# A change to a kernel

A Trainium2 kernel in raw Bass. Each change is traced through the code before it is run; then its result is given, and at the end why.

## The inputs

From the reference program:

~~~python
kernel_name = 'mk_hybrid_d1_jaxref_r8_ae2a3a'
~~~

The reference program's inputs, by name, type and shape:

~~~text
L0_attn_a_inputs: float32 [1, 1024, 512]
L0_attn_a_conv_w: float32 [3, 512, 384]
L0_attn_a_conv_b: float32 [384]
L0_attn_a_wq: float32 [128, 16, 64]
L0_attn_a_bq: float32 [16, 64]
L0_attn_a_wk: float32 [128, 16, 64]
L0_attn_a_bk: float32 [16, 64]
L0_attn_a_wv: float32 [128, 16, 64]
L0_attn_a_bv: float32 [16, 64]
L0_attn_a_wo: float32 [16, 64, 128]
L0_attn_a_bo: float32 [128]
L0_attn_a_proj_w: float32 [128, 512]
L0_attn_a_proj_b: float32 [512]
L0_attn_b_q_w: float32 [512, 512]
L0_attn_b_q_b: float32 [512]
L0_attn_b_k_w: float32 [128, 512]
L0_attn_b_k_b: float32 [128]
L0_attn_b_v_w: float32 [128, 512]
L0_attn_b_v_b: float32 [128]
L0_attn_b_o_w: float32 [512, 512]
L0_attn_b_o_b: float32 [512]
L0_ffn_A: float32 [64, 16, 512]
L0_ffn_B: float32 [64, 512, 16]
L0_ffn_Wr: float32 [64, 512]
~~~

## The kernel

This version passes the check below. Parts that the changes do not touch are left out, as marked.

~~~python
from contextlib import ExitStack
import concourse.bass as bass
from concourse import mybir
F32 = mybir.dt.float32
F32R = mybir.dt.float32r
BF16 = mybir.dt.bfloat16
ALU = mybir.AluOpType
ACT = mybir.ActivationFunctionType
AX_X = mybir.AxisListType.X
P = 128
HALF = 512
EPS = 1e-5
# ... lines 13 to 19 left out
class Core:
    def __init__(self, nc, ctx, T, D):
# ... lines 22 to 27 left out
        self.raw = ctx.enter_context(nc.sbuf_tensor("raw", [P, 8448], F32))
# ... lines 29 to 38 left out
class Chain:
    def __init__(self, engine, semaphore):
        self.engine, self.semaphore, self.count = engine, semaphore, 0
    def link(self, instruction):
        self.count += 1
        instruction.then_inc(self.semaphore, 1)
        self.engine.wait_ge(self.semaphore, self.count)
class LayerNorm:
# ... lines 47 to 72 left out
    def vector_stats(self, dve, chain, tiles, x_loaded=None):
        for i in tiles:
            if x_loaded is not None:
                dve.wait_ge(x_loaded[i], 16)
            dve.bn_stats(self.stats[:, i, :], self.core.x[:, i, :]).then_inc(chain.semaphore, 1)
            chain.count += 1
        dve.wait_ge(chain.semaphore, chain.count)
# ... lines 80 to 86 left out
    def vector_rstd(self, dve, chain, tiles):
        a, b = tiles[0], tiles[-1] + 1
        dve.wait_ge(self.std_ready, b // 4)
        chain.link(dve.reciprocal(self.rstd[:, a:b], self.std[:, a:b]))
    def vector_all(self, dve, chain, between, x_loaded=None):
        self.vector_stats(dve, chain, range(0, 4), x_loaded)
        self.vector_rstd(dve, chain, range(0, 4))
        for i in range(4):
            self.vector_xn(dve, i)
        self.vector_stats(dve, chain, range(4, 8), x_loaded)
        for i in range(4):
            self.vector_lo(dve, i)
        between()
        self.vector_rstd(dve, chain, range(4, 8))
        self.vector_xn(dve, 4)
        self.vector_xn(dve, 5)
        for i in range(4, 8):
            self.vector_lo(dve, i)
            if i + 2 < 8:
                self.vector_xn(dve, i + 2)
    def vector_xn(self, dve, i):
        if i >= 2:
            dve.wait_ge(self.turned, i - 1)
        dve.tensor_scalar(self.xn[:, i % 2, :], self.core.x[:, i, :], self.mv[:, i, 0:1],
                          self.rstd[:, i:i + 1], ALU.subtract, ALU.mult).then_inc(self.xn_ready, 1)
# ... lines 112 to 123 left out
    def scalar_hi(self, act, i):
        act.wait_ge(self.turned, i + 1)
        act.copy(self.part(self.hi, i), self.turned_view(i)).then_inc(self.hi_ready, 1)
def phase_conv(core, scope, qkvT, wa, d):
    nc, tiles, dk = core.nc, core.tiles, core.dk
    sb = lambda name, shape, dt: scope.enter_context(nc.sbuf_tensor(name, shape, dt))
# ... lines 130 to 135 left out
    banks = [scope.enter_context(nc.psum_tensor(f"c_turn{i}", [P, HALF], F32)) for i in range(4)]
    conv_ps = [scope.enter_context(nc.psum_tensor(f"c_conv{i}", [P, HALF], F32)) for i in range(4)]
    ln = LayerNorm(core, scope, "c", 1, banks)
# ... lines 139 to 142 left out
    consts_ready = core.sem("consts_ready")
# ... lines 144 to 158 left out
    with nc.Block() as block:
# ... lines 160 to 174 left out
        def _(pool):
            pool.memset(core.ident[:, :], 0.0).then_inc(ident_zeroed, 1)
            pool.memset(core.eps[:, :], EPS).then_inc(consts_ready, 1)
            pool.wait_ge(ident_zeroed, 1)
            pool.affine_select(out=core.ident[:, :], in_=core.ident[:, :], compare_op=ALU.not_equal, fill=1.0,
                               base=0, pattern=[[-1, P]], channel_multiplier=1).then_inc(consts_ready, 1)
            for part in (ln.hi, ln.lo):
# ... lines 182 to 193 left out
        def _(dve):
            chain = Chain(dve, chain_sem)
            ln.vector_all(dve, chain, lambda: None, x_loaded)
# ... lines 197 to 208 left out
        def _(act):
            for i in range(1, tiles, 2):
                act.dma_start(core.x[:, i, :], x_dram[i]).then_inc(x_loaded[i], 16)
            act.wait_ge(consts_ready, 2)
            for s in range(TAPS):
                act.wait_ge(conv_loaded[s], 16)
                for k in range(dk):
                    act.copy(conv_hi[:, s, k, :], conv_raw[:, s, k, :]).then_inc(conv_hi_ready, 1)
                if s == 0:
                    ln.scalar_std(act, range(0, 4))
                    for i in range(0, 4):
                        ln.scalar_hi(act, i)
            ln.scalar_std(act, range(4, 8))
            for i in range(4, tiles):
                ln.scalar_hi(act, i)
# ... lines 224 to 230 left out
        def _(pe):
            pe.wait_ge(consts_ready, 2)
            for i in range(5):
                ln.tensor_turn(pe, i)
            for u, (h, m) in enumerate(units):
# ... lines 236 to 238 left out
                for s in range(TAPS):
                    pe.wait_ge(ln.lo_ready, (4, 4, 5)[s] if h == 0 else tiles)
                    for k in range(dk):
                        pe.wait_ge(conv_lo_ready, s * dk + k + 1)
                        w = slice(m * P, (m + 1) * P)
                        last = parts_matmul(pe, conv_ps[u % 4][:, :],
                                            (conv_hi[:, s, k, w], conv_lo[:, s, k, w]),
                                            ln.columns(k, h * HALF + s - 1, HALF),
                                            start=(s == 0 and k == 0), stop=(s == TAPS - 1 and k == dk - 1))
                last.then_inc(convolved, 1)
                if u == 0:
                    for i in range(5, tiles):
                        ln.tensor_turn(pe, i)
    return
def phase_block_attention(core, scope, qkvT, wa, d, ffn_raw_loaded):
    nc, tiles = core.nc, core.tiles
    sb = lambda name, shape, dt: scope.enter_context(nc.sbuf_tensor(name, shape, dt))
    ps = lambda name: scope.enter_context(nc.psum_tensor(name, [P, HALF], F32))
# ... lines 257 to 311 left out
    with nc.Block() as block:
# ... lines 313 to 318 left out
        def _(pool):
            count = [0]
            def link(instruction):
                count[0] += 1
                instruction.then_inc(const_chain, 1)
                pool.wait_ge(const_chain, count[0])
# ... lines 325 to 337 left out
            for n in range(G):
                pool.wait_ge(inv_ready, n + 1)
                p = prob[:, n % 3, :].rearrange("p (j k) -> p j k", k=P)
                pool.tensor_tensor(p, p, bcast(row_inv[:, n, :], P), ALU.mult).then_inc(prob_ready, 1)
        @block.tensor
        def _(pe):
# ... lines 344 to 362 left out
            def score(n):
                c, g = n // 4, n % 4
                bank = S_ps[n % 2]
                if n < 2:
                    pe.wait_ge(v_ready, 2 * tiles)
                    pe.wait_ge(consts, 5)
                else:
                    pe.wait_ge(exp_ready, n - 1)
                pe.wait_ge(q_ready, 2 * (2 * c + g // 2 + 1))
                pe.wait_ge(k_ready, 2 * c + g // 2 + 1)
                pe.matmul(bank[:, :], ident16[:, :], mask[:, :, :].rearrange("p j k -> p (j k)"),
                          start=True, stop=True, skip_group_check=True)
                for j in range(4):
                    b, head = pair(j)
                    t = slice((2 * g + b) * P, (2 * g + b + 1) * P)
                    last = pe.matmul(bank[:, j * P:(j + 1) * P], q_pad[:, c % 2, head, t], kT[:, c % 2, t],
                                     start=False, stop=True, skip_group_check=True)
                last.then_inc(scored, 1)
# ... lines 381 to 387 left out
            def mix(n):
                c, g = n // 4, n % 4
                pe.wait_ge(probT_ready, n + 1)
                if n >= 1:
                    pe.wait_ge(oT_lo_ready, n)
                for j in range(4):
                    b, head = pair(j)
                    e = (2 * c + head) * 64
                    last = pe.matmul(O_ps[64 * head:64 * head + 64, b * P:(b + 1) * P], V[:, 2 * g + b, e:e + 64],
                                     probT[:, n % 2, j * P:(j + 1) * P], start=True, stop=True,
                                     skip_group_check=True)
                last.then_inc(mixed, 1)
# ... lines 400 to 407 left out
            for n in range(G + LAG_O + 1):
                if n < G:
                    score(n)
# ... lines 411 to 414 left out
                if LAG_O <= n < G + LAG_O:
                    mix(n - LAG_O)
# ... lines 417 to 428 left out
        def _(act):
# ... lines 430 to 444 left out
            def turned_out(n):
# ... lines 446 to 448 left out
                act.copy(probT[:, n % 2, :], T_ps[:, :]).then_inc(probT_ready, 1)
            def mixed_out(n):
# ... lines 451 to 454 left out
                act.copy(oT_hi[:, g // 2, (g % 2) * 256:(g % 2) * 256 + 256], O_ps[:, 0:256]).then_inc(oT_hi_ready, 1)
# ... lines 456 to 471 left out
        def _(dve):
            def q_out(c, h):
# ... lines 474 to 477 left out
                for head in range(2):
                    r = slice(64 * head, 64 * head + 64)
                    dve.tensor_scalar(q_pad[r, c % 2, head, h * HALF:(h + 1) * HALF], q_bank(c, h)[r, :],
                                      core.bias_cols[r, 3 + c:4 + c], 0.125, ALU.add, ALU.mult).then_inc(q_ready, 1)
            def maximum(n):
                dve.wait_ge(scored, n + 1)
                dve.tensor_reduce(neg_max[:, n, :], S_ps[n % 2][:, :].rearrange("p (j k) -> p j k", k=P),
                                  AX_X, ALU.max, negate=True).then_inc(max_ready, 1)
# ... lines 486 to 503 left out
            for n in range(G + LAG_O + 1):
                if n < G:
                    maximum(n)
# ... lines 507 to 520 left out
                dve.wait_ge(expanded, i + 1)
                bank = (*S_ps, *proj_ps)[i % 4]
                dve.tensor_tensor(core.x[:, i, :], bank[:, :], core.x[:, i, :], ALU.add).then_inc(residual, 1)
            dve.wait_ge(residual, tiles)
RAW_WR, RAW_A, RAW_B = 0, 256, 4352
def load_ffn_weights(core, sp, d, loaded, pieces=(0, 1, 2)):
    places = ((RAW_WR, "WrT", 64), (RAW_A, "AT", 1024), (RAW_B, "Bm", 512))
    for s in pieces:
        at, name, n = places[s]
        chunks = d[name].shape[0] // P
        sp.dma_start(core.raw[:, at:at + chunks * n].rearrange("p (k n) -> p k n", n=n),
                     d[name].rearrange("(k p) n -> p k n", p=P)).then_inc(loaded[s], 16)
def phase_ffn(core, scope, name, loaded, after_split=None, store=None):
    nc, tiles, dk = core.nc, core.tiles, core.dk
    sb = lambda what, shape, dt: scope.enter_context(nc.sbuf_tensor(f"{name}_{what}", shape, dt))
    ps = lambda what: scope.enter_context(nc.psum_tensor(f"{name}_{what}", [P, HALF], F32))
# ... lines 537 to 542 stand in the diff
    spread_f = sb("spread_f", [P, C, P], F32)
    spread = sb("spread", [P, C, P], F32R)
    scoreT = sb("scoreT", [K, HALF], F32)
    score = sb("score", [P, 4, K], F32)
    rest = sb("rest", [P, 4, K], F32)
    top = sb("top", [P, 4, 16], F32)
    gate = sb("gate", [P, 4, K], F32)
    chosen = sb("chosen", [P, 4, K], F32)
# ... lines 551 to 557 stand in the diff
    acc = [ps(f"acc{i}") for i in range(4)]
    up_ps = [ps(f"up{i}") for i in range(2)]
    spread_ps = ps("spread_ps")
    aux = ps("aux")
    ln = LayerNorm(core, scope, name, 0, acc)
    w_hi, w_lo = sem("w_hi"), sem("w_lo")
    spread_chain, spread_built, spread_ready = sem("spread_chain"), sem("spread_built"), sem("spread_ready")
    routed, scoreT_ready, score_turned = sem("routed"), sem("scoreT_ready"), sem("score_turned")
    shifted, expd, gate_ready, gate_turned = sem("shifted"), sem("expd"), sem("gate_ready"), sem("gate_turned")
    gateT_hi_ready, gateT_ready = sem("gateT_hi"), sem("gateT_ready")
    up_done, h_ready, spread_done = sem("up_done"), sem("h_ready"), sem("spread_done")
    hg_ready, hg_hi_ready, hg_lo_ready = sem("hg_ready"), sem("hg_hi_ready"), sem("hg_lo_ready")
    down_done, residual, chain_sem = sem("down_done"), sem("residual"), sem("chain")
    wr_raw = core.raw[:, RAW_WR:RAW_A].rearrange("p (k n) -> p k n", k=dk)
    a_raw = core.raw[:, RAW_A:RAW_B].rearrange("p (k n) -> p k n", k=dk)
    b_raw = core.raw[:, RAW_B:RAW_B + 4096].rearrange("p (c n) -> p c n", c=C)
    pieces = [(wr_raw, wr_hi[:, :, 0:K], wr_lo[:, :, 0:K], 0), (wr_raw, wr_hi[:, :, K:], wr_lo[:, :, K:], 0)]
    for c in range(C):
        cols = slice(c * P, (c + 1) * P)
        pieces.append((a_raw[:, :, cols], a_hi[:, :, cols], a_lo[:, :, cols], 1))
        pieces.append((b_raw[:, c, :], b_hi[:, c, :], b_lo[:, c, :], 2))
    A_AT = lambda c: 2 + 2 * c + 1
    B_AT = lambda c: 2 + 2 * c + 2
    with nc.Block() as block:
        @block.sync
        def _(sp):
            if after_split is not None:
                sp.wait_ge(w_lo, len(pieces))
# ... lines 586 to 593 left out
        def _(pool):
            def split_lo(n):
                raw, hi, lo, _ = pieces[n]
# ... lines 597 to 607 left out
            for n in range(3, len(pieces)):
                split_lo(n)
        @block.vector
        def _(dve):
            chain = Chain(dve, chain_sem)
            def split_hi(n):
                raw, hi, lo, load = pieces[n]
                dve.wait_ge(loaded[load], 16)
                dve.tensor_copy(hi, raw).then_inc(w_hi, 1)
            def top16(half):
                dve.wait_ge(score_turned, half + 1)
                chain.link(dve.tensor_copy(score[:, :, :], aux[:, 0:4 * K].rearrange("p (i k) -> p i k", k=K)))
                for i in range(4):
                    last = dve.max(top[:, i, 0:8], score[:, i, :])
                chain.link(last)
                for i in range(4):
                    last = dve.match_replace(out=rest[:, i, :], in_to_replace=top[:, i, 0:8],
                                             in_values=score[:, i, :], imm_value=-3e38)
                chain.link(last)
                for i in range(4):
                    last = dve.max(top[:, i, 8:16], rest[:, i, :])
                chain.link(last)
# ... lines 630 to 632 left out
                chain.link(last)
                dve.tensor_tensor(gate[:, :, :], score[:, :, :], bcast(top[:, :, 0], K), ALU.subtract)\
                   .then_inc(shifted, 1)
                chain.link(dve.tensor_tensor(chosen[:, :, :], rest[:, :, :], score[:, :, :], ALU.not_equal))
                dve.wait_ge(expd, half + 1)
                chain.link(dve.tensor_tensor(gate[:, :, :], gate[:, :, :], chosen[:, :, :], ALU.mult))
                chain.link(dve.tensor_reduce(total[:, 0:4], gate[:, :, :], AX_X, ALU.add))
                chain.link(dve.reciprocal(total[:, 4:8], total[:, 0:4]))
                for r in range(2):
                    dve.scalar_tensor_tensor(out=gate2[:, :, r, :], in0=gate[:, :, :], scalar=2.0,
                                             in1=bcast(total[:, 4:8], K), op0=ALU.mult, op1=ALU.mult)\
                       .then_inc(gate_ready, 1)
            def gateT_lo(half):
                dve.wait_ge(gateT_hi_ready, half + 1)
                g = gateT[K:2 * K, half, :]
                dve.tensor_tensor(g, aux[K:2 * K, :], g.bitcast(F32), ALU.subtract).then_inc(gateT_ready, 1)
            def scale(u):
                dve.wait_ge(h_ready, u + 1)
# ... lines 651 to 670 stand in the diff
                if u == 3:
                    top16(1)
                    gateT_lo(1)
                if u % C == C - 1:
                    half = u // C
                    dve.wait_ge(down_done, u + 1)
                    for i in range(4 * half, 4 * half + 4):
                        dve.tensor_tensor(core.x[:, i, :], acc[i % 4][:, :], core.x[:, i, :], ALU.add)\
                           .then_inc(residual, 1)
            dve.wait_ge(residual, tiles)
        @block.scalar
        def _(act):
            def scoreT_out(half):
                act.wait_ge(routed, half + 1)
                if half:
                    act.wait_ge(score_turned, half)
                act.copy(scoreT[:, :], aux[0:K, :]).then_inc(scoreT_ready, 1)
            def exponent(half):
                act.wait_ge(shifted, half + 1)
                act.activation(gate[:, :, :], gate[:, :, :], ACT.Exp).then_inc(expd, 1)
            def gateT_hi(half):
                act.wait_ge(gate_turned, half + 1)
# ... lines 693 to 701 stand in the diff
                    act.wait_ge(down_done, u - 1)
                act.copy(hg_hi[:, u % 2, :], hg[:, u % 2, :]).then_inc(hg_hi_ready, 1)
            ln.scalar_std(act, range(0, 4))
            for i in range(0, 4):
                ln.scalar_hi(act, i)
            ln.scalar_std(act, range(4, 8))
            scoreT_out(0)
# ... lines 709 to 721 stand in the diff
                    exponent(1)
                    gateT_hi(1)
        @block.tensor
        def _(pe):
            def route(half):
                pe.wait_ge(ln.lo_ready, 4 * half + 4)
                pe.wait_ge(w_lo, 2)
                if half:
                    pe.wait_ge(gateT_ready, half)
                for k in range(dk):
                    last = parts_matmul(pe, aux[:, :], (wr_hi[:, k, :], wr_lo[:, k, :]),
                                        ln.columns(k, half * HALF, HALF), start=(k == 0), stop=(k == dk - 1))
                last.then_inc(routed, 1)
            def turn_scores(half):
                pe.wait_ge(scoreT_ready, half + 1)
# ... lines 737 to 745 left out
            def up(u):
                half, c = u // C, u % C
                pe.wait_ge(ln.lo_ready, 4 * half + 4)
                if half == 0:
                    pe.wait_ge(w_lo, A_AT(c))
                if u >= 2:
                    pe.wait_ge(h_ready, u - 1)
                cols = slice(c * P, (c + 1) * P)
                for k in range(dk):
                    last = parts_matmul(pe, up_ps[u % 2][:, :], (a_hi[:, k, cols], a_lo[:, k, cols]),
                                        ln.columns(k, half * HALF, HALF), start=(k == 0), stop=(k == dk - 1))
                last.then_inc(up_done, 1)
            def spread_gates(u):
                half, c = u // C, u % C
                pe.wait_ge(gateT_ready, half + 1)
                if u >= 1:
                    pe.wait_ge(hg_ready, u)
                pe.matmul(spread_ps[:, :], spread[:, c, :], gateT[:, half, :], start=True, stop=True)\
                  .then_inc(spread_done, 1)
            def down(u):
                half, c = u // C, u % C
                pe.wait_ge(hg_lo_ready, u + 1)
                if half == 0:
                    pe.wait_ge(w_lo, B_AT(c))
                for i in range(4):
                    t = slice(i * P, (i + 1) * P)
                    if c == 0 and half:
                        pe.wait_ge(residual, i + 1)
                    last = parts_matmul(pe, acc[i][:, :], (hg_hi[:, u % 2, t], hg_lo[:, u % 2, t]),
                                        (b_hi[:, c, :], b_lo[:, c, :]), start=(c == 0), stop=(c == C - 1))
                last.then_inc(down_done, 1)
            for i in range(4):
                ln.tensor_turn(pe, i)
            route(0)
            up(0)
# ... lines 781 to 794 stand in the diff
                if u == 2:
                    turn_scores(1)
                if u == 3:
                    turn_gates(1)
RAW_Q, RAW_K, RAW_V, RAW_O = 0, 2048, 2560, 6400
HEADS, GROUPS, DH = 32, 8, 16
PER = HEADS // GROUPS
OPERAND = 96
def load_gqa_weights(core, sp, d, loaded):
    for s, (at, name, n) in enumerate(((RAW_K, "kwT", 128), (RAW_V, "vwT", 128), (RAW_Q, "qwT", 512),
                                       (RAW_O, "owT", 512))):
        sp.dma_start(core.raw[:, at:at + core.dk * n].rearrange("p (k n) -> p k n", n=n),
                     d[name].rearrange("(k p) n -> p k n", p=P)).then_inc(loaded[s], 16)
def phase_gqa_projections(core, scope, b, loaded):
    nc, tiles, dk = core.nc, core.tiles, core.dk
    sb = lambda what, shape, dt: scope.enter_context(nc.sbuf_tensor(f"p_{what}", shape, dt))
    ps = lambda what: scope.enter_context(nc.psum_tensor(f"p_{what}", [P, HALF], F32))
# ... lines 812 to 817 left out
    ln = LayerNorm(core, scope, "p", 0, turn_ps)
# ... lines 819 to 821 left out
    zeroed, chain_sem = sem("zeroed"), sem("chain")
    b["consts_ready"] = sem("consts_ready")
    b["k_loaded"] = sem("k_loaded")
    raw = lambda at, n: core.raw[:, at:at + dk * n].rearrange("p (k n) -> p k n", n=n)
    pieces = [(raw(RAW_K, P), 0), (raw(RAW_V, P), 1)]
    pieces += [(raw(RAW_Q, 512)[:, :, m * P:(m + 1) * P], 2) for m in range(4)]
    units = [(w, h) for w in range(6) for h in range(2)]
    bias = lambda w: core.bias_cols[:, (24, 25, 20, 21, 22, 23)[w]:(24, 25, 20, 21, 22, 23)[w] + 1]
    def target(w, h, part):
        t = slice(h * HALF, (h + 1) * HALF)
        return (kT_hi, kT_lo)[part][:, t] if w == 0 else b["qT"][part][:, w - 2, t]
    with nc.Block() as block:
        @block.sync
        def _(sp):
            sp.wait_ge(lo_ready, 2)
            for g in range(GROUPS):
                for r in range(4):
                    src = (kT_hi, kT_lo)[r % 2][DH * g:DH * (g + 1), :].bitcast(F32)
                    sp.dma_start(b["k_op"][DH * r:DH * (r + 1), g, :].bitcast(F32), src).then_inc(b["k_loaded"], 16)
# ... lines 841 to 858 stand in the diff
            def split_hi(n):
                piece, load = pieces[n]
                dve.wait_ge(loaded[load], 16)
                dve.tensor_copy(w_hi[:, n, :, :], piece).then_inc(w_hi_ready, 1)
# ... lines 863 to 869 stand in the diff
                    dve.wait_ge(v_turned, h + 1)
                    dve.tensor_copy(b["v"][:, 4 * h:4 * h + 4, :, 0:DH],
                                    v_ps[:, :].rearrange("p (i g e) -> p i g e", i=4, g=GROUPS)).then_inc(v_ready, 1)
                    continue
                dve.wait_ge(hi_ready, u + 1)
                dve.scalar_tensor_tensor(out=target(w, h, 1), in0=out_ps[u % 3][:, :], scalar=bias(w),
                                         in1=target(w, h, 0).bitcast(F32), op0=ALU.add, op1=ALU.subtract)\
                   .then_inc(lo_ready, 1)
                n += 1
            dve.wait_ge(lo_ready, n)
            dve.wait_ge(v_ready, 2)
        @block.scalar
        def _(act):
            ln.scalar_std(act, range(0, 4))
            for i in range(4):
                ln.scalar_hi(act, i)
            ln.scalar_std(act, range(4, 8))
            for i in range(4, 8):
                ln.scalar_hi(act, i)
# ... lines 889 to 893 left out
        def _(pe):
# ... lines 895 to 902 left out
            for i in range(4):
                ln.tensor_turn(pe, i)
            pe.wait_ge(w_lo_ready, 2)
            for u, (w, h) in enumerate(units):
                if u == 1:
                    for i in range(4, 8):
                        ln.tensor_turn(pe, i)
                pe.wait_ge(ln.lo_ready, 4 * h + 4)
# ... lines 911 to 917 left out
                for k in range(dk):
                    last = parts_matmul(pe, out_ps[u % 3][:, :], (w_hi[:, w, k, :], w_lo[:, w, k, :]),
                                        ln.columns(k, h * HALF, HALF), start=(k == 0), stop=(k == dk - 1))
# ... lines 921 to 923 left out
def phase_gqa_core(core, scope, b, d, ffn_loaded, ob_row):
    nc, tiles = core.nc, core.tiles
    sb = lambda what, shape, dt: scope.enter_context(nc.sbuf_tensor(f"g_{what}", shape, dt))
    sem = lambda what: core.sem(f"g_{what}")
    STAGES, UNITS = 2 * GROUPS, tiles
    SCALE = 0.25 * LN2
    q_op = sb("q_op", [OPERAND, 2, 2, PER, HALF], F32R)
    prob = sb("prob", [P, 2, PER, HALF], F32)
    neg_max = sb("neg_max", [P, 2, 16], F32)
    maxT_hi, maxT_lo = (sb(f"maxT_{s}", [16, 2, P], F32R) for s in ("hi", "lo"))
    mixT = sb("mixT", [P, HALF], F32)
    den_inv = sb("den_inv", [P, 16], F32)
    S_ps = [scope.enter_context(nc.psum_tensor(f"g_S{i}", [P, 2 * HALF], F32)) for i in range(2)]
    E_ps = [scope.enter_context(nc.psum_tensor(f"g_E{i}", [P, HALF], F32)) for i in range(2)]
    mix_ps = scope.enter_context(nc.psum_tensor("g_mix", [P, HALF], F32))
    turn_ps = scope.enter_context(nc.psum_tensor("g_turn", [P, HALF], F32))
    q_loaded = [sem(f"q_loaded{s}") for s in range(2)]
    m_loaded = [sem(f"m_loaded{s}") for s in range(2)]
    rows_zeroed, scored, max_ready = sem("rows_zeroed"), sem("scored"), sem("max_ready")
    max_turned, maxT_ready, maxT_hi_ready = sem("max_turned"), sem("maxT_ready"), sem("maxT_hi_ready")
# ... lines 944 to 951 stand in the diff
            def load_queries(g):
                slot = g % 2
                if g >= 2:
                    sp.wait_ge(keyed, PER * UNITS * 2 * (g - 1))
                for j in range(PER):
                    head = PER * g + j
                    rows = slice(DH * (head % 8), DH * (head % 8) + DH)
                    for r in range(4):
                        src = b["qT"][r // 2][rows, head // 8, :].bitcast(F32).rearrange("d (h t) -> d h t", h=2)
                        sp.dma_start(q_op[DH * r:DH * (r + 1), slot, :, j, :].bitcast(F32), src)\
                          .then_inc(q_loaded[slot], 16)
                if g >= 2:
                    sp.dma_start(q_op[64:66, slot].bitcast(F32), q_op[66:68, slot].bitcast(F32))\
                      .then_inc(q_loaded[slot], 16)
            def load_maxima(n):
                slot, half = n // 2 % 2, n % 2
                sp.wait_ge(maxT_ready, n + 1)
                for r, part in enumerate((maxT_hi, maxT_lo)):
                    sp.dma_start(q_op[64 + r:65 + r, slot, half, :, :].bitcast(F32).rearrange("p j t -> p (j t)"),
                                 part[:, n % 2, :].bitcast(F32)).then_inc(m_loaded[n % 2], 16)
            load_queries(0)
            sp.dma_start(ob_row[:, :], d["bias_rows"][0:1, 1536:2048].broadcast_to([P, HALF])).then_inc(ob_loaded, 16)
            load_queries(1)
# ... lines 975 to 982 stand in the diff
            pool.wait_ge(rows_zeroed, 1)
            pool.wait_ge(ob_loaded, 16)
            for i in range(tiles):
                pool.tensor_tensor(core.x[:, i, :], core.x[:, i, :], ob_row[:, :], ALU.add).then_inc(x_biased, 1)
            pool.wait_ge(x_biased, tiles)
        @block.tensor
        def _(pe):
            def score(n, t):
                g, half, i, j = n // 2, n % 2, t // PER, t % PER
                s = 16 * n + t
                if t == 0:
                    slot_loads = [16 * (16 + (1 if k >= 2 else 0)) for k in range(GROUPS)]
                    pe.wait_ge(q_loaded[g % 2], sum(slot_loads[g % 2:g + 1:2]))
                if s == 0:
                    pe.wait_ge(rows_zeroed, 1)
                if s >= 2:
                    pe.wait_ge(max_ready, s - 1)
                for h in range(2):
                    last = pe.matmul(S_ps[s % 2][:, h * HALF:(h + 1) * HALF],
                                     q_op[:, g % 2, half, j, i * P:(i + 1) * P],
                                     b["k_op"][:, g, h * HALF:(h + 1) * HALF], start=True, stop=True)
                last.then_inc(scored, 1)
            def key_scores(n, u, j):
                g, half = n // 2, n % 2
                e = PER * (UNITS * n + u) + j
                if u == 0 and j == 0:
                    pe.wait_ge(m_loaded[n % 2], 32 * (n // 2 + 1))
                if e >= 2:
                    pe.wait_ge(exp_ready, e - 1)
                pe.matmul(E_ps[e % 2][:, :], b["k_op"][:, g, u * P:(u + 1) * P], q_op[:, g % 2, half, j, :],
                          start=True, stop=True).then_inc(keyed, 1)
            def mix(k):
                n, u = k // UNITS, k % UNITS
                pe.wait_ge(exp_ready, PER * (k + 1))
                if u == 0 and n >= 1:
                    pe.wait_ge(mixT_ready, n)
                for j in range(PER):
                    last = pe.matmul(mix_ps[32 * j:32 * j + 32, :], b["v"][:, u, n // 2, :], prob[:, k % 2, j, :],
                                     start=(u == 0), stop=(u == UNITS - 1), skip_group_check=True)
# ... lines 1022 to 1062 stand in the diff
            for n in range(STAGES):
                for u in range(UNITS):
                    for j in range(PER):
                        k = UNITS * n + u
                        e = PER * k + j
                        act.wait_ge(keyed, e + 1)
                        if k >= 2 and j == 0:
                            act.wait_ge(mixed, k - 1)
                        act.activation(prob[:, k % 2, j, :], E_ps[e % 2][:, :], ACT.Exp, scale=SCALE)\
                           .then_inc(exp_ready, 1)
                    if u == 0 and n >= 1:
                        act.wait_ge(mixed, UNITS * n)
                        if n >= 2:
                            act.wait_ge(mix_turned, n - 1)
                        act.copy(mixT[:, :], mix_ps[:, :]).then_inc(mixT_ready, 1)
            act.wait_ge(mixed, UNITS * STAGES)
            act.wait_ge(mix_turned, STAGES - 1)
            act.copy(mixT[:, :], mix_ps[:, :]).then_inc(mixT_ready, 1)
        @block.vector
        def _(dve):
            def maximum(n, t):
                i, j = t // PER, t % PER
                s = 16 * n + t
                dve.wait_ge(scored, s + 1)
                if t == 0 and n >= 2:
                    dve.wait_ge(max_turned, n - 1)
                dve.tensor_reduce(neg_max[:, n % 2, 4 * j + i:4 * j + i + 1], S_ps[s % 2][:, :], AX_X, ALU.max,
                                  negate=True).then_inc(max_ready, 1)
            def maxima_out(n):
                dve.wait_ge(max_turned, n + 1)
                if n >= 2:
                    dve.wait_ge(m_loaded[n % 2], 32 * (n // 2))
                hi, lo = maxT_hi[:, n % 2, :], maxT_lo[:, n % 2, :]
                dve.tensor_copy(hi, turn_ps[0:16, 0:P]).then_inc(maxT_hi_ready, 1)
                dve.wait_ge(maxT_hi_ready, n + 1)
                dve.tensor_tensor(lo, turn_ps[0:16, 0:P], hi.bitcast(F32), ALU.subtract).then_inc(maxT_ready, 1)
            def normalise(n):
                g, half = n // 2, n % 2
                dve.wait_ge(mix_turned, n + 1)
                v = turn_ps[:, :].rearrange("p (i j e) -> p i j e", i=4, e=32)
                dve.reciprocal(den_inv[:, :], turn_ps[:, :].rearrange("p (a e) -> p a e", e=32)[:, :, DH])\
                   .then_inc(inv_ready, 1)
                dve.wait_ge(inv_ready, n + 1)
                out = b["o"][:, 4 * half:4 * half + 4, PER * DH * g:PER * DH * (g + 1)]
                inv = den_inv[:, :].rearrange("p (i j) -> p i j", j=PER)
                for i in range(4):
# ... lines 1109 to 1126 stand in the diff
    nc, tiles, dk = core.nc, core.tiles, core.dk
    sb = lambda what, shape, dt: scope.enter_context(nc.sbuf_tensor(f"o_{what}", shape, dt))
    ps = lambda what: scope.enter_context(nc.psum_tensor(f"o_{what}", [P, HALF], F32))
    sem = lambda what: core.sem(f"o_{what}")
    w_hi, w_lo = (sb(f"w_{s}", [P, dk, HALF], F32R) for s in ("hi", "lo"))
    oT_hi, oT_lo = (sb(f"oT_{s}", [P, dk, core.T], F32R) for s in ("hi", "lo"))
    turn_ps = [ps(f"turn{i}") for i in range(4)]
    out_ps = [ps(f"out{i}") for i in range(4)]
    w_hi_ready, w_lo_ready, turned = sem("w_hi"), sem("w_lo"), sem("turned")
    hi_ready, lo_ready, projected, residual = sem("hi_ready"), sem("lo_ready"), sem("projected"), sem("residual")
    raw = core.raw[:, RAW_O:RAW_O + 2048].rearrange("p (k n) -> p k n", k=dk)
    view = lambda i: turn_ps[i % 4][:, :].rearrange("p (k t) -> p k t", t=P)
    with nc.Block() as block:
        @block.sync
        def _(sp):
            sp.wait_ge(w_lo_ready, dk)
            load_ffn_weights(core, sp, d, ffn_loaded, pieces=(2,))
# ... lines 1144 to 1173 left out
        def _(act):
            for i in range(tiles):
                act.wait_ge(turned, i + 1)
                act.copy(oT_hi[:, :, i * P:(i + 1) * P], view(i)).then_inc(hi_ready, 1)
# ... lines 1178 to 1196 left out
def hybrid_layer(nc, d, out, T, D, until=99):
    out_dram = out.rearrange("o (i p) d -> (o i) p d", p=P)
    with ExitStack() as ctx:
# ... lines 1200 to 1222 left out
        if until > 2:
            with ExitStack() as outer:
                t = lambda name, shape, dt: outer.enter_context(nc.sbuf_tensor(name, shape, dt))
                b = {"v": t("b_v", [P, core.tiles, GROUPS, 32], F32), "k_op": t("b_k_op", [OPERAND, GROUPS, T], F32R),
# ... lines 1227 to 1286 left out
~~~

## The check

Each version is built for the chip and then run in the instruction-level simulator with its race detector on. The run must end, and the outputs must be finite and agree with the reference within bounds. A version can fail by a data race, a semaphore race, a deadlock, NaN or inf, wrong values, a read of memory that it has not written, or a refusal by the build. The simulator fills memory that was never written with NaN and refuses most reads of bytes that still belong to an earlier tile.

## Change 1, to the kernel above

~~~diff
--- before.py
+++ after.py
@@ -537,6 +537,7 @@
     sem = lambda what: core.sem(f"{name}_{what}")
     K, C = 64, 8
     UNITS = 2 * C
+    AHEAD = 4
     wr_hi, wr_lo = (sb(f"wr_{s}", [P, dk, 2 * K], F32R) for s in ("hi", "lo"))
     a_hi, a_lo = (sb(f"a_{s}", [P, dk, C * P], F32R) for s in ("hi", "lo"))
     b_hi, b_lo = (sb(f"b_{s}", [P, C, HALF], F32R) for s in ("hi", "lo"))
@@ -551,7 +552,7 @@
     total = sb("total", [P, 8], F32)
     gate2 = sb("gate2", [P, 4, 2, K], F32)
     gateT = sb("gateT", [P, 2, HALF], F32R)
-    h_sb = sb("h_sb", [P, 2, HALF], F32)
+    h_sb = sb("h_sb", [P, AHEAD + 1, HALF], F32)
     hg = sb("hg", [P, 2, HALF], F32)
     hg_hi = sb("hg_hi", [P, 2, HALF], F32R)
     hg_lo = sb("hg_lo", [P, 2, HALF], F32R)
@@ -651,20 +652,20 @@
                 dve.wait_ge(spread_done, u + 1)
                 if u >= 2:
                     dve.wait_ge(hg_hi_ready, u - 1)
-                dve.tensor_tensor(hg[:, u % 2, :], spread_ps[:, :], h_sb[:, u % 2, :], ALU.mult).then_inc(hg_ready, 1)
+                dve.tensor_tensor(hg[:, u % 2, :], spread_ps[:, :], h_sb[:, u % (AHEAD + 1), :], ALU.mult).then_inc(hg_ready, 1)
             def scale_lo(u):
                 dve.wait_ge(hg_hi_ready, u + 1)
                 dve.tensor_tensor(hg_lo[:, u % 2, :], hg[:, u % 2, :], hg_hi[:, u % 2, :].bitcast(F32),
                                   ALU.subtract).then_inc(hg_lo_ready, 1)
             for n in range(3):
                 split_hi(n)
-            ln.vector_all(dve, chain, lambda: [split_hi(n) for n in range(3, 6)])
+            ln.vector_all(dve, chain, lambda: [split_hi(n) for n in range(3, 2 + 2 * AHEAD)])
             dve.wait_ge(spread_built, 1)
             dve.tensor_copy(spread[:, :, :], spread_f[:, :, :]).then_inc(spread_ready, 1)
             top16(0)
             gateT_lo(0)
             for u in range(UNITS):
-                for n in range(6 + 2 * u, min(8 + 2 * u, len(pieces))):
+                for n in range(2 + 2 * (u + AHEAD), min(4 + 2 * (u + AHEAD), len(pieces))):
                     split_hi(n)
                 scale(u)
                 scale_lo(u)
@@ -693,9 +694,9 @@
                 act.copy(gateT[:, half, :], aux[:, :]).then_inc(gateT_hi_ready, 1)
             def h_out(u):
                 act.wait_ge(up_done, u + 1)
-                if u >= 2:
-                    act.wait_ge(hg_ready, u - 1)
-                act.copy(h_sb[:, u % 2, :], up_ps[u % 2][:, :]).then_inc(h_ready, 1)
+                if u > AHEAD:
+                    act.wait_ge(hg_ready, u - AHEAD)
+                act.copy(h_sb[:, u % (AHEAD + 1), :], up_ps[u % 2][:, :]).then_inc(h_ready, 1)
             def hg_high(u):
                 act.wait_ge(hg_ready, u + 1)
                 if u >= 2:
@@ -709,13 +710,14 @@
             h_out(0)
             for i in range(4, 8):
                 ln.scalar_hi(act, i)
-            h_out(1)
+            for u in range(1, AHEAD):
+                h_out(u)
             exponent(0)
             gateT_hi(0)
             for u in range(UNITS):
                 hg_high(u)
-                if 1 <= u < UNITS - 1:
-                    h_out(u + 1)
+                if u + AHEAD < UNITS:
+                    h_out(u + AHEAD)
                 if u == 2:
                     scoreT_out(1)
                 if u == 3:
@@ -781,14 +783,15 @@
             turn_scores(0)
             for i in range(4, 8):
                 ln.tensor_turn(pe, i)
-            up(1)
+            for u in range(1, AHEAD):
+                up(u)
             turn_gates(0)
             pe.wait_ge(spread_ready, 1)
             pe.wait_ge(ln.lo_ready, tiles)
             for u in range(UNITS):
                 spread_gates(u)
-                if 1 <= u < UNITS - 1:
-                    up(u + 1)
+                if u + AHEAD < UNITS:
+                    up(u + AHEAD)
                 down(u)
                 if u == 1:
                     route(1)
@@ -841,18 +844,19 @@
             sp.wait_ge(b["k_loaded"], 16 * 4 * GROUPS)
         @block.gpsimd
         def _(pool):
-            pool.memset(b["v"][:, :, :, :], 0.0).then_inc(zeroed, 1)
-            pool.wait_ge(zeroed, 1)
-            pool.memset(b["k_op"][64:OPERAND, :, :].bitcast(F32), 0.0).then_inc(zeroed, 1)
-            pool.wait_ge(zeroed, 2)
-            pool.memset(b["v"][:, :, :, DH:DH + 1], 1.0).then_inc(b["consts_ready"], 1)
-            pool.wait_ge(b["consts_ready"], 1)
-            pool.memset(b["k_op"][64:66, :, :].bitcast(F32), 1.0).then_inc(b["consts_ready"], 1)
-            pool.wait_ge(b["consts_ready"], 2)
             for n, (piece, _) in enumerate(pieces):
                 pool.wait_ge(w_hi_ready, n + 1)
                 pool.tensor_tensor(w_lo[:, n, :, :], piece, w_hi[:, n, :, :].bitcast(F32), ALU.subtract)\
                     .then_inc(w_lo_ready, 1)
+                if n == 1:
+                    pool.memset(b["v"][:, :, :, :], 0.0).then_inc(zeroed, 1)
+            pool.wait_ge(zeroed, 1)
+            pool.memset(b["v"][:, :, :, DH:DH + 1], 1.0).then_inc(b["consts_ready"], 1)
+            pool.wait_ge(b["consts_ready"], 1)
+            pool.memset(b["k_op"][64:OPERAND, :, :].bitcast(F32), 0.0).then_inc(zeroed, 1)
+            pool.wait_ge(zeroed, 2)
+            pool.memset(b["k_op"][64:66, :, :].bitcast(F32), 1.0).then_inc(b["consts_ready"], 1)
+            pool.wait_ge(b["consts_ready"], 2)
         @block.vector
         def _(dve):
             chain = Chain(dve, chain_sem)
@@ -863,7 +867,7 @@
             split_hi(0)
             split_hi(1)
             ln.vector_all(dve, chain, lambda: [split_hi(n) for n in range(2, 6)])
-            dve.wait_ge(b["consts_ready"], 2)
+            dve.wait_ge(b["consts_ready"], 1)
             n = 0
             for u, (w, h) in enumerate(units):
                 if w == 1:
@@ -944,8 +948,10 @@
     keyed, exp_ready, mixed, mixT_ready = sem("keyed"), sem("exp_ready"), sem("mixed"), sem("mixT_ready")
     mix_turned, inv_ready, o_ready = sem("mix_turned"), sem("inv_ready"), sem("o_ready")
     ob_loaded, x_biased = sem("ob_loaded"), sem("x_biased")
-    SHARE = [3, 3, 2, 2, 2, 2, 2, 0]
-    FIRST = [sum(SHARE[:u]) for u in range(UNITS)]
+    LEAD = UNITS + 2
+    SLOTS = STAGES * UNITS + LEAD + 1
+    turns_maxima = lambda s: s // UNITS - 1 if s % UNITS == 0 and 1 <= s // UNITS <= STAGES else -1
+    turns_mix = lambda s: (s - LEAD - 2) // UNITS - 1 if (s - LEAD - 2) % UNITS == 0 else -1
     with nc.Block() as block:
         @block.sync
         def _(sp):
@@ -975,8 +981,8 @@
             load_ffn_weights(core, sp, d, ffn_loaded, pieces=(0, 1))
             for n in range(STAGES):
                 load_maxima(n)
-                if n >= 2 and n % 2 == 0 and n // 2 + 1 < GROUPS:
-                    load_queries(n // 2 + 1)
+                if n % 2 == 1 and 2 <= n // 2 + 2 < GROUPS:
+                    load_queries(n // 2 + 2)
         @block.gpsimd
         def _(pool):
             pool.memset(q_op[64:OPERAND].bitcast(F32), 0.0).then_inc(rows_zeroed, 1)
@@ -1022,41 +1028,32 @@
                 last.then_inc(mixed, 1)
             def turn_maxima(n):
                 pe.wait_ge(max_ready, 16 * (n + 1))
-                if n >= 2:
-                    pe.wait_ge(o_ready, n - 1)
+                if n >= 3:
+                    pe.wait_ge(o_ready, n - 2)
                 pe.transpose(turn_ps[0:16, 0:P], neg_max[:, n % 2, :], core.ident[:, :]).then_inc(max_turned, 1)
             def turn_mix(n):
                 pe.wait_ge(mixT_ready, n + 1)
-                pe.wait_ge(maxT_ready, min(n + 2, STAGES))
+                pe.wait_ge(maxT_ready, min(n + 3, STAGES))
                 if n >= 1:
                     pe.wait_ge(o_ready, n)
                 for i in range(4):
                     last = pe.transpose(turn_ps[:, i * P:(i + 1) * P], mixT[:, i * P:(i + 1) * P], core.ident[:, :])
                 last.then_inc(mix_turned, 1)
-            for t in range(16):
-                score(0, t)
-            turn_maxima(0)
-            for n in range(STAGES):
-                for u in range(UNITS):
-                    k = UNITS * n + u
-                    count = SHARE[u] if n + 1 < STAGES else 0
-                    key_scores(n, u, 0)
-                    key_scores(n, u, 1)
-                    if k >= 1:
-                        mix(k - 1)
-                    if u == 2 and n >= 1:
-                        turn_mix(n - 1)
-                    if count > 0:
-                        score(n + 1, FIRST[u])
-                    key_scores(n, u, 2)
-                    if count > 1:
-                        score(n + 1, FIRST[u] + 1)
-                    key_scores(n, u, 3)
-                    if count > 2:
-                        score(n + 1, FIRST[u] + 2)
-                    if u == UNITS - 1 and n + 1 < STAGES:
-                        turn_maxima(n + 1)
-            mix(UNITS * STAGES - 1)
+            for s in range(SLOTS):
+                k = s - LEAD
+                for j in range(3):
+                    if 0 <= k < STAGES * UNITS:
+                        key_scores(k // UNITS, k % UNITS, j)
+                    if j < 2 and s < STAGES * UNITS:
+                        score(s // UNITS, 2 * (s % UNITS) + j)
+                if k >= 1:
+                    mix(k - 1)
+                if turns_maxima(s) >= 0:
+                    turn_maxima(turns_maxima(s))
+                if turns_mix(s) >= 0:
+                    turn_mix(turns_mix(s))
+                if 0 <= k < STAGES * UNITS:
+                    key_scores(k // UNITS, k % UNITS, 3)
             turn_mix(STAGES - 1)
         @block.scalar
         def _(act):
@@ -1109,18 +1106,14 @@
                     last = dve.tensor_tensor(out[:, i, :].rearrange("p (j e) -> p j e", e=DH), v[:, i, :, 0:DH],
                                              bcast(inv[:, i, :], DH), ALU.mult)
                 last.then_inc(o_ready, 1)
-            for t in range(16):
-                maximum(0, t)
-            maxima_out(0)
-            for n in range(STAGES):
-                for u in range(UNITS):
-                    if u == 2 and n >= 1:
-                        normalise(n - 1)
-                    if n + 1 < STAGES:
-                        for t in range(FIRST[u], FIRST[u] + SHARE[u]):
-                            maximum(n + 1, t)
-                        if u == UNITS - 1:
-                            maxima_out(n + 1)
+            for s in range(SLOTS):
+                if s < STAGES * UNITS:
+                    for j in range(2):
+                        maximum(s // UNITS, 2 * (s % UNITS) + j)
+                if turns_maxima(s) >= 0:
+                    maxima_out(turns_maxima(s))
+                if turns_mix(s) >= 0:
+                    normalise(turns_mix(s))
             normalise(STAGES - 1)
             dve.wait_ge(o_ready, STAGES)
 def phase_gqa_output(core, scope, o, d, loaded, ffn_loaded):
~~~

### Trace

1. The hunks, in order.
- FFN: adds `AHEAD = 4`; `h_sb` grows from 2 to 5 slots of 512 fp32.
- FFN vector: `scale` reads `h_sb[:, u % 5]`; the ranges of `split_hi` become 3..9, then 10+2u..11+2u.
- FFN scalar: `h_out` waits `hg_ready >= u - 4` for u > 4; `h_out(1..3)` come before `exponent(0)`, then `h_out(u + 4)` in the loop.
- FFN tensor: `up(1..3)` come before `turn_gates(0)`, then `up(u + 4)` in the loop.
- Projections: the pool memsets of `v` and `k_op` move behind the weight splits; the vector wait on `consts_ready` drops from 2 to 1.
- GQA core: `SHARE`/`FIRST` become `LEAD`, `SLOTS`, `turns_maxima`, `turns_mix`; `load_queries` is issued at odd n; the waits in `turn_maxima` (`o_ready`) and `turn_mix` (`maxT_ready`) change; the tensor and vector loops become slot loops.

2. FFN space. `h_sb` goes from 4096 to 10240 bytes per partition. The printed FFN buffers: wr 4096, a 32768, b 32768, the two spreads 8192, scoreT 2048, score/rest/gate/chosen 4096, top and total 288, gate2 2048, gateT 4096, h_sb 10240, the hg trio 12288. These sum to 112928. LayerNorm's hi, lo and xn are about 36864 if they hold 4 x 1024 twice and 2 x 512 fp32, and raw plus x are 50176. The total is near 200000 against roughly 212992. Some declarations are left out, but the visible margin is above 5 KiB.

3. Does `h_sb` keep a slot until it is read? `h_out(5)` writes slot 0, last read by `scale(0)`, which makes `hg_ready` 1; the wait is 5 - 4 = 1. `h_out(10)` waits 6, the increment of `scale(5)`. `h_out(15)` waits 11, that of `scale(10)`. The PSUM side is guarded by `pe.wait_ge(h_ready, u - 1)` before `up(u)` reuses `up_ps[u % 2]`. Both close.

4. Are the weight splits early enough? `up(3)` waits `w_lo >= A_AT(3) = 9`, pieces 0..8; the vector engine has split 0..9 inside `vector_all`. In trip u, `up(u + 4)` waits 11 + 2u, whose last piece is 10 + 2u, and the vector trip splits that before `scale(u)`. At u = 3 pieces 16 and 17 finish the list of 18. At u = 4 the range is empty. No piece is skipped.

5. Can the FFN order stall? In trip 3, PE runs `spread_gates(3)`, `up(7)`, `down(3)`, `turn_gates(1)`; ACT runs `hg_high(3)`, `h_out(7)`, `exponent(1)`; DVE runs `scale(3)`, `scale_lo(3)`, `top16(1)`. `up(7)` waits `h_ready` 6, from `h_out(5)` in ACT trip 1. `top16(1)` needs `turn_scores(1)` from PE trip 2, fed by `scoreT_out(1)` after `h_out(6)`, whose `up(6)` was issued earlier in PE trip 2. In trip 11 `up(15)` is last. No cycle appears.

6. Projections. Do the moved memsets leave anything unwritten or crossed? `v` zeros increment `zeroed` to 1, pool waits 1, then the ones column raises `consts_ready` to 1. DVE writes only `0:DH` of `v`, after that value, so the zero fill is ordered before it. The DMAs write `k_op` rows 0..63, disjoint from the memset rows 64..95, and pool waits `consts_ready` 2 before its block ends. Pool needs six `w_hi_ready` increments, all made in `vector_all` before DVE waits `consts_ready`. This hunk holds.

7. Core indices. With STAGES = 16 and UNITS = 8, LEAD is 10 and SLOTS is 128 + 11 = 139. Slot 0 issues scores 0 and 1 of stage 0. Slot 10 starts `key_scores(0, 0, ...)`. Slot 127 issues scores 14 and 15 of stage 15; slot 138 has k = 128 and runs `mix(127)`. Every score, key score and mix is issued once. `turns_maxima` is 0 at slot 8, 1 at slot 16, 2 at slot 24, 15 at slot 128. `turns_mix` is -1 at slot 12, 0 at slot 20, 1 at slot 28, 14 at slot 132; `turn_mix(15)` follows the loop.

8. Do the queries block the maxima? At n = 1, SP runs `load_queries(2)`, waiting `keyed` >= 4 * 8 * 2 * 1 = 64, the end of stage 1 (k = 15, slot 25). `load_maxima(2)` is behind it, but stage 2's key scores start only at slot 26. Group 2 is needed by the scores at slot 32. The order itself is feasible.

9. Is `turn_ps` free when `turn_maxima(2)` writes it at slot 24 with no `o_ready` wait (`if n >= 3`)? `normalise(0)` sits at DVE slot 20. `turn_maxima(2)` waits `max_ready` 48, whose last increment comes from the maximum at slot 23, behind `normalise(0)` in the DVE queue, which the Trainium skill's PSUM page calls strict FIFO. With the last `tensor_reduce` complete, the older reads precede it on the in-order datapath. The looser `o_ready` count does not by itself produce the first failure.

10. Can `turn_mix(0)` be reached and passed? The new line is `pe.wait_ge(maxT_ready, min(n + 3, STAGES))`, so at slot 20 PE waits `maxT_ready >= 3`. The only increment of `maxT_ready` is the last line of `maxima_out`, one per call. `maxima_out(0)` is at DVE slot 8, `maxima_out(1)` at slot 16, `maxima_out(2)` at slot 24.

11. Could the third increment come anyway? `maxima_out(2)` waits `max_turned >= 3`, made by `turn_maxima(2)`, which PE issues at slot 24, behind `turn_mix(0)` in its own program. It also needs `max_ready` 48. At slot 20 PE has issued stage 2 scores only up to t = 2 * 4 + 1 = 9, hence at most 16 * 2 + 10 = 42 maxima. PE waits on DVE, and DVE needs scores 10..15 and a transpose that stand behind PE's wait. `maxT_ready` stays at 2.

12. Does the old count agree? Formerly `turn_mix(m)` ran at unit 2 of stage m + 1, after `turn_maxima(m + 1)`, so m + 2 increments were available and m + 2 were awaited. In the new slots `turn_mix(m)` is at 8m + 20, between `turn_maxima(m + 1)` at 8m + 16 and `turn_maxima(m + 2)` at 8m + 24. Again only m + 2 are available, while m + 3 are awaited.

13. Are the other conditions at slot 20 reachable, so that this stall is met? `mixT_ready` 1 needs `mixed` 8; `mix(7)` is at slot 18, and ACT copies after the four exponents of k = 8, whose last key score ends slot 18. PE therefore arrives at slot 20 and stops there. DVE stops on `normalise(0)`, waiting `mix_turned` 1; SP stops on `keyed` 64. The cycle exists on every schedule.

14. Weighing. The FFN and projection edits close. The `maxT_ready` count in `turn_mix(0)` cannot be met because its producer follows it on PE, and this is independent of timing. The forecast is a deadlock in the GQA core at slot 20.

Verdict before the run: it deadlocks (chance of passing: 3 in 100).

### Result

The version deadlocked.

~~~text
DeadlockException: Deadlock detected!
simulate(): machine quiescent with 52 timeline(s) still parked — deadlock:
  core 0 I-4016: parked on SemWait { wait: SyncWait { sync_type: semaphore, id: 121, ant_name: Some("g_keyed"), wait_mode: sem_ge_imm, wait_value: Some(64), wait_reg: None }, receive_overhead_ns: 0 }
  core 0 I-4452: parked on SemWait { wait: SyncWait { sync_type: semaphore, id: 119, ant_name: Some("g_maxT_ready"), wait_mode: sem_ge_imm, wait_value: Some(3), wait_reg: None }, receive_overhead_ns: 29 }
~~~

## Trying a fix

Steps 10 to 12 found it: I-4452, on `g_maxT_ready` for 3, is `turn_mix(0)`; I-4016, on `g_keyed` for 64, is `load_queries(2)`. A repair awaits m + 2. `turn_maxima` slipped oppositely: `normalise(n - 2)` makes `o_ready` n - 1, not n - 2.

~~~diff
--- before.py
+++ after.py
@@ -1029,10 +1029,10 @@
             def turn_maxima(n):
                 pe.wait_ge(max_ready, 16 * (n + 1))
-                if n >= 3:
-                    pe.wait_ge(o_ready, n - 2)
+                if n >= 2:
+                    pe.wait_ge(o_ready, n - 1)
                 pe.transpose(turn_ps[0:16, 0:P], neg_max[:, n % 2, :], core.ident[:, :]).then_inc(max_turned, 1)
             def turn_mix(n):
                 pe.wait_ge(mixT_ready, n + 1)
-                pe.wait_ge(maxT_ready, min(n + 3, STAGES))
+                pe.wait_ge(maxT_ready, min(n + 2, STAGES))
                 if n >= 1:
                     pe.wait_ge(o_ready, n)
~~~

`turn_mix(m)` at slot 8m + 20 now needs only `maxima_out(m + 1)` from slot 8m + 16. `turn_maxima(n)` at 8n + 8 needs `normalise(n - 2)` from 8n + 4, so both waits are reachable and cover the last reads of `turn_ps`. Query and maxima loads close in the same slot order. The remaining risk is a fault in left-out lines or the space of the larger `h_sb`, which seems small. Chance of passing: 90 in 100.

The patched version passed the check.

The pass confirms `turn_mix`'s count of m + 2, which cures the cycle, and that the larger `h_sb` fits; the patched version was not run on a chip. The patch gives up only the change's two altered counts in the GQA core. The forecast's "needs only `maxima_out(m + 1)`" is false: `turn_mix` also waits `mixT_ready` and, from n = 1, `o_ready`. No run tested the `o_ready` hunk alone, so its necessity is not proven.

## Why change 1 failed

The deciding rule is the code's: a wait cannot need an increment that depends on something issued behind the wait on the waiting engine. Before the change, `turn_mix` awaited m + 2, and `turn_maxima(m + 1)` stood ahead of it on PE. A chip would hang as well; the Trainium skill's page on debugging hangs lists unsatisfiable semaphore waits as a cause.

The trace in hindsight. Steps 10 and 11 decided it, and step 12 gave the right count.

Step 4 is false in "has split 0..9 inside `vector_all`": 0..2 are split before that call, and only 3..9 inside it. Step 6 is false in "all made in `vector_all`": of the six, pieces 0 and 1 are split before it, and 2..5 inside. Step 1 is false in "move behind the weight splits" for the zero fill of `v`: under `if n == 1:` it is issued after the split of piece 1 and ahead of those of pieces 2..5. None of these affects the cycle.

Step 2 assumed LayerNorm shapes from left-out lines, and step 5 leaned on left-out bodies; the pass bears out that the space suffices and the order runs. The looser `o_ready` wait of step 9 was never run past slot 20. The patched version waits `n - 1` from n = 2, so whether the looser count passes remains open. The patched version keeps `load_queries` at odd n, as step 8 found feasible.

To carry over. When a software pipeline's slots are rearranged or a wait count is raised, find the producer call that makes the last awaited increment and check that nothing it needs is issued behind the wait on the waiting engine.
